# A change to a kernel

A Trainium2 kernel in Tile. Each change is traced through the code before it is run; then its result is given, and at the end why.

## The inputs

The reference program's inputs, by name, type and shape:

~~~text
x: float32 [16, 128, 128]
ctx_1024: float32 [16, 128, 128]
mask_Bx1xS2_ik1: int32 [16, 1, 128]
L0_attn_q_w: float32 [128, 128]
L0_attn_k_w: float32 [128, 128]
L0_attn_v_w: float32 [128, 128]
L0_attn_w1: float32 [32, 128]
L0_attn_w2: float32 [512, 32]
L0_attn_conv_w: float32 [512, 3]
L0_attn_bt_w: float32 [32, 128]
L0_attn_bt_b: float32 [32]
L0_attn_o_w: float32 [128, 256]
L0_attn_omega: float32 [1, 1, 1, 2]
L0_attn_phi: float32 [1, 1, 1, 2]
L0_xattn_Wq: float32 [128, 128]
L0_xattn_bq: float32 [128]
L0_xattn_Wk: float32 [128, 128]
L0_xattn_bk: float32 [128]
L0_xattn_Wv: float32 [128, 128]
L0_xattn_bv: float32 [128]
L0_xattn_Wo: float32 [128, 128]
L0_xattn_bo: float32 [128]
L0_xattn_g0: float32 [128]
L0_xattn_beta0: float32 [128]
L0_ffn_gate_w: float32 [8, 128]
L0_ffn_w_up: float32 [8, 384, 128]
L0_ffn_w_down: float32 [8, 128, 192]
L0_ffn_sg_gate: float32 [192, 128]
L0_ffn_sg_up: float32 [192, 128]
L0_ffn_sg_down: float32 [128, 192]
L1_attn_key: float32 [256, 2, 128]
L1_attn_value: float32 [256, 2, 128]
L1_attn_in_proj_weight: float32 [384, 128]
L1_attn_out_weight: float32 [128, 128]
L1_xattn_W: float32 [128, 256]
L1_xattn_b: float32 [128]
L1_ffn_W1: float32 [8, 128, 512]
L1_ffn_b1: float32 [8, 512]
L1_ffn_W2: float32 [8, 512, 128]
L1_ffn_b2: float32 [8, 128]
L1_ffn_Wr: float32 [128, 8]
L1_ffn_br: float32 [8]
~~~

## The kernel

This version passes the check below. Parts that the changes do not touch are left out, as marked.

~~~python
from contextlib import ExitStack
import concourse.bass as bass
import concourse.tile as tile
from concourse import mybir
from concourse.ap import dram_disjoint_views
from concourse.masks import make_identity
from concourse._compat import with_exitstack
F32 = mybir.dt.float32
I32 = mybir.dt.int32
U32 = mybir.dt.uint32
AF = mybir.ActivationFunctionType
ALU = mybir.AluOpType
AX = mybir.AxisListType
B, T, D = 16, 128, 128
N = B * T
H, HD, R = 16, 8, 2
C = 8
NC = T // C
G = 4
NG = B // G
E = 8
F0, HALF0 = 384, 192
F1 = 512
NEG = -1e30
EPS = 1e-5
NT0, NT1 = (2 * N + E * 127) // 128, (N + E * 127) // 128
ATT_SCALE = HD ** -0.5
X_SCALE = D ** -0.5
def bc(ap, axis, n):
    ap = ap.unsqueeze(axis)
    shape = list(ap.shape)
    shape[axis] = n
    return ap.to_broadcast(shape)
@with_exitstack
def tile_decoder(ctx: ExitStack, tc: tile.TileContext, a, out):
# ... lines 36 to 47 stand in the diff
        t = t[: shape[0], :n]
        if len(shape) == 3:
            t = t.rearrange("p (a b) -> p a b", a=shape[1])
        return t
    ident = const.tile([128, 128], F32, name="ident")
    make_identity(nc, ident)
    heads = const.tile([128, H], F32, name="heads")
    P.memset(heads, 1.0)
    P.affine_select(
        out=heads, in_=heads, pattern=[[-HD, H]], compare_op=ALU.is_ge, fill=0.0,
        base=0, channel_multiplier=1,
    )
    P.affine_select(
        out=heads, in_=heads, pattern=[[HD, H]], compare_op=ALU.is_ge, fill=0.0,
        base=HD - 1, channel_multiplier=-1,
    )
    experts_i = const.tile([128, E], I32, name="experts_i")
    P.iota(experts_i, pattern=[[1, E]], base=0, channel_multiplier=0)
# ... lines 66 to 71 left out
    eps_w = const.tile([128, 1], F32, name="eps_w")
    V.memset(eps_w, 1e-6)
    def load(name, shape, eng=None, pool=None):
        t = (pool or const).tile(shape, F32, name="sb_" + name)
        (eng or nc.sync).dma_start(out=t, in_=a[name])
        return t
    def load_row(name, n, eng=None, pool=None):
        t = (pool or const).tile([128, n], F32, name="sb_" + name)
        (eng or nc.scalar).dma_start(out=t, in_=a[name].partition_broadcast(128))
        return t
    dram = ctx.enter_context(tc.tile_pool(name="rows", bufs=1, space=bass.MemoryType.DRAM))
    xs0 = dram.tile([N, D], F32, name="xs0")
    ys0 = nc.dram_tensor("ys0", (2 * N, D), F32).ap()
    xs1 = dram.tile([N, D + 4], F32, name="xs1")
    before = const.tile([128, 128], F32, name="before")
    P.memset(before, 1.0)
    P.affine_select(
        out=before, in_=before, pattern=[[1, 128]], compare_op=ALU.is_gt, fill=0.0,
        base=0, channel_multiplier=-1,
# ... lines 91 to 93 left out
    lane_i = const.tile([128, 1], I32, name="lane_i")
    P.iota(lane_i, pattern=[[0, 1]], base=0, channel_multiplier=1)
    lane = const.tile([128, 1], F32, name="lane")
    V.tensor_copy(lane, lane_i)
    place_i = const.tile([128, B], I32, name="place_i")
    P.iota(place_i, pattern=[[T, B]], base=1, channel_multiplier=1)
    place = const.tile([128, B], F32, name="place")
    V.tensor_copy(place, place_i)
    across_i = const.tile([128, 128], I32, name="across_i")
    P.iota(across_i, pattern=[[1, 128]], base=0, channel_multiplier=0)
    across = const.tile([128, 128], F32, name="across")
    V.tensor_copy(across, across_i)
    number_i = const.tile([128, NT0], I32, name="number_i")
    P.iota(number_i, pattern=[[1, NT0]], base=0, channel_multiplier=0)
    number = const.tile([128, NT0], F32, name="number")
    V.tensor_copy(number, number_i)
    def layernorm(dst, src, uid, n=G, act=False):
        st = stat.tile([128, G, 6], F32, tag="st", name=f"st_{uid}")
        mv = stat.tile([128, G, 2], F32, tag="mv", name=f"mv_{uid}")
        for g in range(n):
            V.bn_stats(st[:, g, :], src[:, g, :])
            V.bn_aggr(mv[:, g, :], st[:, g, :])
        sd = stat.tile([128, G], F32, tag="sd", name=f"sd_{uid}")
        S.activation(sd[:, :n], mv[:, :n, 1], AF.Sqrt, bias=eps_ln)
        rs = stat.tile([128, G], F32, tag="rs", name=f"rs_{uid}")
        V.reciprocal(rs[:, :n], sd[:, :n])
        if act:
            nb = stat.tile([128, G], F32, tag="nb", name=f"nb_{uid}")
            V.scalar_tensor_tensor(nb[:, :n], mv[:, :n, 0], -1.0, rs[:, :n], ALU.mult, ALU.mult)
            for g in range(n):
                S.activation(
                    dst[:, g, :], src[:, g, :], AF.Identity, bias=nb[:, g : g + 1],
                    scale=rs[:, g : g + 1],
                )
            return
        for g in range(n):
            V.tensor_scalar(
                dst[:, g, :], src[:, g, :], mv[:, g, 0:1], rs[:, g : g + 1],
                ALU.subtract, ALU.mult,
            )
    def flip(dst, src, uid, eng=None):
        ps = bank([128, G, 128], f"fl_{uid}")
# ... lines 136 to 164 stand in the diff
        for i in range(3):
            nc.gpsimd.dma_start(
# ... lines 167 to 354 stand in the diff
    xbq, xbk = (load(f"x_b{k}", [D, 1], pool=late) for k in "qk")
    xbv, xbo, xg, xbeta = (load_row(f"x_{k}", D, pool=late) for k in ("bv", "bo", "g", "beta"))
    gw = load("m_gw", [D, E], pool=late)
    sup = late.tile([D, F0], F32, name="sup")
    nc.sync.dma_start(out=sup, in_=a["m_up"][:, E, :])
    sdn = late.tile([128, 2, D], F32, name="sdn")
# ... lines 361 to 474 stand in the diff
    f2b = fw.tile([128, D], F32, name="sb_f2_b")
    P.memset(f2b, 0.0)
    nc.scalar.dma_start(out=f2b[:E], in_=a["f2_b"])
    rw = load("r_w", [D, E], nc.scalar, pool=fw)
    rb = load_row("r_b", E, pool=fw)
    ipw = load("ip_w", [D, 3 * D], nc.scalar, pool=fw)
    opw = load("op_w", [D, D], nc.scalar, pool=fw)
    cw1 = load("c1_w", [D, D], nc.scalar, pool=fw)
    cw2 = load("c2_w", [D, D], nc.scalar, pool=fw)
    cb = load_row("c_b", D, pool=fw)
    def flat(t):
        return t.rearrange("p g t -> p (g t)")
    def groups(shape, tag, pool=None, bufs=NG):
        return [
            (pool or work).tile(shape, F32, tag=tag, bufs=bufs, name=f"{tag}_{i}_{g4}")
            for i in [next(count)] for g4 in range(NG)
        ]
    count = iter(range(1000))
    def flipped(x, nm):
        xt = groups([128, G, 128], "xt")
        for g4 in range(NG):
            flip(xt[g4], x[g4], f"{nm}_{g4}")
        return xt
    with tc.tile_pool(name="xatt", bufs=2, side="right") as xp:
# ... lines 499 to 502 left out
        for g4 in range(NG):
            mi = xp.tile([128, G, T], I32, tag="mi", name=f"mi_{g4}")
            nc.scalar.dma_start(
                out=mi, in_=a["mask"][g4 * G : (g4 + 1) * G].partition_broadcast(128)
# ... lines 507 to 509 left out
            cs = slice(g4 * 512, (g4 + 1) * 512)
            ps = bank([128, 512], f"pk_{g4}")
            PE.matmul(ps, lhsT=xwk, rhs=ctxT[:, cs], start=True, stop=True)
            S.activation(flat(kt[g4]), ps, AF.Identity, bias=xbk)
# ... lines 514 to 522 left out
        for g4 in range(NG):
# ... lines 524 to 527 left out
        mx = groups([128, G], "mx", xp)
        rs = groups([128, G], "rs", xp)
        for g4 in range(NG):
# ... lines 531 to 537 left out
        for g4 in range(NG):
# ... lines 539 to 541 left out
        for g4 in range(NG):
# ... lines 543 to 545 left out
        for g4 in range(NG):
            flip(wT[g4], sc[g4], f"wt_{g4}")
        oT = groups([128, G, T], "qx", xp)
        for g4 in range(NG):
# ... lines 550 to 554 left out
        for g4 in range(NG):
# ... lines 556 to 562 left out
        for g4 in range(NG):
# ... lines 564 to 568 left out
        for g4 in range(NG):
# ... lines 570 to 573 left out
        at = pool.tile([128, B, E], F32, bufs=1, name=f"at_{uid}")
# ... lines 575 to 580 left out
    def sort(pool, hots, NT, uid, weights=None):
        K = len(hots)
        def tile_(shape, name, dt=F32):
# ... lines 584 to 597 left out
        for k, sh in enumerate((1, 2, 4, 8)):
            s_, d_ = runs[k % 2], runs[1 - k % 2]
            V.tensor_tensor(d_[:, 8:, :], s_[:, 8:, :], s_[:, 8 - sh : 8 - sh + B, :], ALU.add)
        run = runs[0]
# ... lines 602 to 609 left out
        for k, sh in enumerate((1, 2, 4)):
            s_, d_ = ends[k % 2], ends[1 - k % 2]
            V.tensor_tensor(d_[:, 4:], s_[:, 4:], s_[:, 4 - sh : 4 - sh + E], ALU.add)
        end = ends[1][:, 4:]
# ... lines 614 to 620 left out
        base = tile_([128, E], "base")
# ... lines 622 to 676 left out
    with tc.tile_pool(name="mix", bufs=2, side="right") as mp:
        for g4 in range(NG):
# ... lines 679 to 682 left out
        acc = groups([128, G, D], "acc", mp)
        ps = bank([128, B, E], "plg")
        for b in range(B):
            PE.matmul(ps[:, b, :], lhsT=x2T[b // G][:, b % G, :], rhs=gw, start=True, stop=True)
        lg = mp.tile([128, B, E], F32, bufs=1, name="lg0")
# ... lines 688 to 699 left out
        _, ej_i, got = sort(mp, (hot1, hot2), NT0, "a", (p1, e2))
# ... lines 701 to 712 left out
        hid, turn = {}, iter(range(1000))
# ... lines 714 to 721 left out
        def down(key, ws, n):
            h1, h2 = hid.pop(key)
            py = bank([128, G, D], f"py_{key}")
            for k in range(n):
                ts = slice(k * 128, (k + 1) * 128)
# ... lines 727 to 729 left out
        def up_all(g4):
            pg, pu, pt = (bank([128, 512], f"p{n}_s{g4}") for n in ("g", "u", "t"))
# ... lines 732 to 760 left out
        def up(q):
# ... lines 762 to 765 left out
            xT_ = mp.tile([128, G, 128], F32, tag="xsT", name=f"xsa_{q}")
            S.copy(xT_[:, :n], ps[:, :n])
            pg, pu, pt = (bank([128, 512], f"p{m}_{q}") for m in ("g", "u", "t"))
# ... lines 769 to 788 left out
        for g4 in range(NG + 1):
# ... lines 790 to 807 left out
        x3 = groups([128, G, D], "xa", act)
        for g4 in range(NG):
# ... lines 810 to 817 left out
    with tc.tile_pool(name="batt", bufs=2, side="right") as bp:
# ... lines 819 to 823 left out
        ps = bank([128, 2, 128], "prep")
# ... lines 825 to 830 left out
        for g4 in range(NG):
# ... lines 832 to 852 left out
                pr = bp.tile([128, 8, B, B], F32, tag="pr", bufs=4, name=f"bpr_{k}_{j}")
# ... lines 854 to 858 left out
        def sums(k):
            ps = scs[k] = bank([128, 512], f"psc_{k}")
            for v in range(2):
                for c in range(4):
                    u = 2 * c + v
                    pr = prs[k, u // 4]
                    PE.matmul(
                        ps[32 * c : 32 * (c + 1), :],
                        lhsT=summed[:, v].rearrange("p a h -> p (a h)"),
                        rhs=pr[:, (u % 4) * 2 : (u % 4) * 2 + 2].rearrange("p t s u -> p (t s u)"),
                        start=(v == 0), stop=(v == 1),
                    )
            del prs[k, 0], prs[k, 1]
# ... lines 872 to 904 left out
        def project(k):
            pv = pvs.pop(k)
            ps = bank([128, 2, D], f"pob_{k}")
            for j in range(2):
                for u in range(B // 2):
                    PE.matmul(
                        ps[:, j, :],
                        lhsT=pv[:, u, j * 8 : (j + 1) * 8, :].rearrange("p t s -> p (t s)"),
                        rhs=opw, start=(u == 0), stop=False,
                    )
                t0 = k * PB + j * 8
                PE.matmul(
                    ps[:, j, :], lhsT=x3p[:, t0 : t0 + 8, :].rearrange("p t s -> p (t s)"),
                    rhs=ident, start=False, stop=True,
                )
            V.tensor_copy(x4[k // 2][:, (k % 2) * 2 : (k % 2) * 2 + 2, :], ps)
# ... lines 921 to 926 left out
        for g4 in range(NG):
            layernorm(x4[g4], x4[g4], f"x4_{g4}", act=True)
    with tc.tile_pool(name="last", bufs=2, side="right") as lp:
# ... lines 930 to 936 left out
        x5 = groups([128, G, D], "xa", act)
        for g4 in range(NG):
# ... lines 939 to 946 left out
        for g4 in range(NG):
            P.memset(x5w[g4][:, :, D:], 0.0)
        for g4 in range(NG):
            layernorm(x5[g4], yc[g4], f"x5_{g4}")
        x5T = flipped(x5, "x5")
        ps = bank([128, B, E], "plr")
        for b in range(B):
            PE.matmul(ps[:, b, :], lhsT=x5T[b // G][:, b % G, :], rhs=rw, start=True, stop=True)
        lg = lp.tile([128, B, E], F32, bufs=1, name="lg1")
# ... lines 956 to 963 left out
        for g4 in range(NG):
# ... lines 965 to 995 left out
            w1s[j] = lp.tile([128, F1], F32, tag="w1", bufs=6, name=f"w1_{j}")
# ... lines 997 to 1038 left out
                accs[q] = lp.tile([128, G, D], F32, tag="acc", name=f"acc_{q}")
# ... lines 1040 to 1095 left out
    sh = np.concatenate([f("L0_ffn_sg_gate"), f("L0_ffn_sg_up")], 0)[None]
    up = np.concatenate([f("L0_ffn_w_up"), sh], 0)
    up = np.concatenate([up[:, :128], up[:, 192:320], up[:, 128:192], up[:, 320:]], 1)
# ... lines 1099 to 1126 left out
~~~

## The check

Each version is built for the chip and then run in the instruction-level simulator with its race detector on. The run must end, and the outputs must be finite and agree with the reference within bounds. A version can fail by a data race, a semaphore race, a deadlock, NaN or inf, wrong values, a read of memory that it has not written, or a refusal by the build. The simulator fills memory that was never written with NaN and refuses most reads of bytes that still belong to an earlier tile. Tile gives a tile its slot at its first write; tiles of one tag take their slots in the order in which the code first writes them, while other ready work may be reordered; a deadlock over slots is found when the kernel is built. The race detector takes semaphore waits and drains, with what follows from them, as order. Queue order serves between TensorE's matmuls and transposes, except in the row-tile case below; on another engine it does not order a compute instruction's write after an earlier compute instruction's read, whatever the distance. It also counts as data races, when nothing orders them, two engines on one PSUM bank and 32-partition quadrant, reads included; two matmuls from different row tiles of one tiling mode into one bank and quadrant; and two Pool instructions in which different Q7 cores both read or both write the same 16 partitions, the cores being counted from each operand's start partition. A wait on an engine's compute instruction covers its earlier compute instructions. Most reads of SBUF or PSUM bytes last written under another tensor's name are refused, padding included.

## Change 1, to the kernel above

~~~diff
--- before.py
+++ after.py
@@ -36,12 +36,10 @@
     nc = tc.nc
     V, S, P, PE = nc.vector, nc.scalar, nc.gpsimd, nc.tensor
     const = ctx.enter_context(tc.tile_pool(name="const", bufs=1))
-    psum = ctx.enter_context(
-        tc.tile_pool(name="psum", bufs=8, space=bass.MemoryType.PSUM)
-    )
     stat = ctx.enter_context(tc.tile_pool(name="stat", bufs=4))
-    def bank(shape, name):
-        t = psum.tile([128, 512], F32, tag="bank", name=name)
+    psum = []
+    def bank(shape, name, tag="bank", bufs=8):
+        t = psum[-1].tile([128, 512], F32, tag=tag, bufs=bufs, name=name)
         n = 1
         for s in shape[1:]:
             n *= s
@@ -136,29 +134,45 @@
         for g in range(G):
             PE.transpose(ps[:, g, :], src[:, g, :], ident)
         (eng or S.copy)(dst, ps)
+    act = ctx.enter_context(tc.tile_pool(name="act", bufs=NG))
+    x1 = [act.tile([128, G, D], F32, tag="xa", name=f"x1_{g4}") for g4 in range(NG)]
     path = ExitStack()
+    psum.append(path.enter_context(tc.tile_pool(name="pps", bufs=1, space=bass.MemoryType.PSUM)))
     pw = path.enter_context(tc.tile_pool(name="path", bufs=1, side="right"))
-    xT = load("xT", [D, N], pool=pw)
+    ap = path.enter_context(tc.tile_pool(name="recur", bufs=2, side="right"))
+    CB = NC * G
+    xP = pw.tile([D, NG, 512], F32, name="xP")
     wqkb = load("wqkb", [D, 288], pool=pw)
     vw = load("vw", [D, D], nc.scalar, pool=pw)
     owT = load("owT", [D, R, D], nc.scalar, pool=pw)
-    vals = pw.tile([128, B, D], F32, name="vals")
-    for g4 in range(NG):
-        ps = bank([128, G, 128], f"psv_{g4}")
-        for g in range(G):
-            b = g4 * G + g
-            PE.matmul(ps[:, g, :], lhsT=xT[:, b * T : (b + 1) * T], rhs=vw, start=True, stop=True)
-        V.tensor_copy(vals[:, g4 * G : (g4 + 1) * G, :], ps)
-    qT, kT, pT_, dg = {}, {}, {}, {}
-    for hf in range(2):
-        for r in range(R):
-            for d_, n_ in ((qT, "qT"), (kT, "kT"), (pT_, "pT"), (dg, "dg")):
-                d_[hf, r] = pw.tile([128, 128, C], F32, name=f"{n_}_{hf}_{r}")
-    with tc.tile_pool(name="chunk", bufs=1, side="right") as cp, tc.tile_pool(
-        name="ctmp", bufs=2, side="right"
-    ) as ct:
-        btb = cp.tile([128, R * H], F32, name="btb")
-        nc.scalar.dma_start(out=btb, in_=a["bt_b"].partition_broadcast(128))
+    ws = [pw.tile([128, R, 512], F32, name=f"w_{u}") for u in range(NG)]
+    wbs = [pw.tile([128, R, 512], F32, name=f"wb_{u}") for u in range(NG)]
+    vals = [pw.tile([128, G, D], F32, name=f"vals_{u}") for u in range(NG)]
+    same = pw.tile([128, 128], F32, name="same")
+    V.tensor_copy(same.rearrange("p (h d) -> p h d", d=HD), bc(heads, 2, HD))
+    inner_i = pw.tile([128, 1], I32, name="inner_i")
+    V.tensor_scalar(inner_i, lane_i, HD - 1, None, ALU.bitwise_and)
+    inner = pw.tile([128, 1], F32, name="inner")
+    V.tensor_copy(inner, inner_i)
+    e8 = pw.tile([128, HD], F32, name="e8")
+    V.tensor_scalar(e8, number[:, :HD], inner, None, ALU.is_equal)
+    eye8 = pw.tile([128, HD, CB], F32, name="eye8")
+    V.tensor_copy(eye8, bc(e8, 2, CB))
+    after = pw.tile([128, C], F32, name="after")
+    V.tensor_scalar(after, number[:, :C], inner, NEG, ALU.is_gt, ALU.mult)
+    sel = pw.tile([128, C, H, C], F32, name="sel")
+    P.memset(sel, 0.0)
+    for i in range(C):
+        P.tensor_copy(sel[:, i, :, i], heads)
+    quarter = pw.tile([128, 4], F32, name="quarter")
+    V.tensor_reduce(quarter, heads.rearrange("p (j q) -> p q j", q=4), AX.X, ALU.add)
+    owm = pw.tile([128, R, 4, D], F32, name="owm")
+    for r in range(R):
+        P.tensor_tensor(owm[:, r], bc(owT[:, r, :], 1, 4), bc(quarter, 2, D), ALU.mult)
+    def directions(cp):
+        xT = [cp.tile([D, 512], F32, name=f"xT_{u}") for u in range(NG)]
+        for u in range(NG):
+            (nc.sync, nc.scalar)[u % 2].dma_start(out=xT[u], in_=a["xT"][:, u * 512 : (u + 1) * 512])
         w1 = load("w1T3", [D, 96], nc.scalar, pool=cp)
         w2c = load("w2T3", [96, 512], nc.scalar, pool=cp)
         cw = cp.tile([96, 512], F32, name="cw")
@@ -167,188 +181,375 @@
                 out=cw[32 * i : 32 * (i + 1), :],
                 in_=a["convT"][i, :].partition_broadcast(32),
             )
-        V.tensor_tensor(w2c, w2c, cw, ALU.mult)
+        btb = cp.tile([128, R * H], F32, name="btb")
+        nc.scalar.dma_start(out=btb, in_=a["bt_b"].partition_broadcast(128))
         om = cp.tile([128, R], F32, name="om")
         nc.scalar.dma_start(out=om, in_=a["omega"].partition_broadcast(128))
         ph = cp.tile([128, R], F32, name="ph")
         nc.scalar.dma_start(out=ph, in_=a["phi"].partition_broadcast(128))
-        pos_i = cp.tile([128, C], I32, name="pos_i")
-        P.iota(pos_i, pattern=[[1, C]], base=0, channel_multiplier=C)
-        V.tensor_scalar(pos_i, pos_i, T - 1, None, ALU.bitwise_and)
-        pos = cp.tile([128, C], F32, name="pos")
-        V.tensor_copy(pos, pos_i)
-        th = cp.tile([128, C, R], F32, name="th")
-        V.tensor_tensor(th, bc(pos, 2, R), bc(om, 1, C), ALU.mult)
-        V.tensor_tensor(th, th, bc(ph, 1, C), ALU.add)
+        V.tensor_tensor(w2c, w2c, cw, ALU.mult)
+        in4 = cp.tile([128, 4, 4, H], F32, name="in4")
+        P.memset(in4, 0.0)
+        for v in range(4):
+            P.tensor_copy(in4[:, v, v, :], heads)
+        out4 = cp.tile([64, 4, 128], F32, name="out4")
+        ps = bank([64, 4, 128], "pso4", "u", 1)
+        for v in range(4):
+            PE.transpose(ps[:, v, :], in4[:, v].rearrange("p a h -> p (a h)"), ident)
+        V.tensor_copy(out4, ps)
+        pos_i = cp.tile([128, C, NC], I32, name="pos_i")
+        P.iota(pos_i, pattern=[[1, C], [C, NC]], base=0, channel_multiplier=0)
+        pos = cp.tile([128, T], F32, name="pos")
+        V.tensor_copy(pos, pos_i.rearrange("p k c -> p (k c)"))
+        th = cp.tile([128, R, T], F32, name="th")
+        for r in range(R):
+            V.tensor_scalar(th[:, r], pos, om[:, r : r + 1], ph[:, r : r + 1], ALU.mult, ALU.add)
         trig = []
         two_pi = 6.283185307179586
         c1 = 6.28125
         c2 = 0.0019350051879882812
         c3 = two_pi - c1 - c2
-        for nm, quarter in (("cos", 0.25), ("sin", 0.0)):
-            n_ = cp.tile([128, C, R], F32, name="n_" + nm)
-            V.tensor_scalar(n_, th, 1.0 / two_pi, quarter, ALU.mult, ALU.add)
+        for nm, turn in (("cos", 0.25), ("sin", 0.0)):
+            n_ = cp.tile([128, R, T], F32, name="n_" + nm)
+            V.tensor_scalar(n_, th, 1.0 / two_pi, turn, ALU.mult, ALU.add)
             V.tensor_scalar(n_, n_, 12582912.0, None, ALU.add)
             V.tensor_scalar(n_, n_, 12582912.0, None, ALU.subtract)
-            y = cp.tile([128, C, R], F32, name="y_" + nm)
+            y = cp.tile([128, R, T], F32, name="y_" + nm)
             V.scalar_tensor_tensor(y, n_, -c1, th, ALU.mult, ALU.add)
             V.scalar_tensor_tensor(y, n_, -c2, y, ALU.mult, ALU.add)
             V.scalar_tensor_tensor(y, n_, -c3, y, ALU.mult, ALU.add)
-            if quarter:
+            if turn:
                 V.tensor_scalar(y, y, two_pi / 4, None, ALU.add)
             V.tensor_scalar(y, y, 3.141592, -3.141592, ALU.min, ALU.max)
             S.activation(y, y, AF.Sin)
             trig.append(y)
-        cos, sin = trig
-        eye8 = cp.tile([128, C, H, HD], F32, name="eye8")
-        V.memset(eye8, 0.0)
-        for d in range(HD):
-            V.memset(eye8[:, d, :, d], 1.0)
-        lr = cp.tile([96, B, T], F32, name="lr")
-        V.memset(lr[0:32, :, 0:2], 0.0)
-        V.memset(lr[32:64, :, 0:1], 0.0)
-        for g4 in range(NG):
-            ps = bank([96, G, T], f"pslr_{g4}")
-            PE.matmul(
-                ps.rearrange("p a b -> p (a b)"), lhsT=w1,
-                rhs=xT[:, g4 * 512 : (g4 + 1) * 512], start=True, stop=True,
-            )
-            for i in range(3):
-                sh = 2 - i
+        lr = cp.tile([96, NG, 512], F32, name="lr")
+        P.memset(lr[0:32, :, 0 : 64 + G], 0.0)
+        P.memset(lr[32:64, :, 0:G], 0.0)
+        def lowrank(u):
+            (V.tensor_copy if u % 2 else S.copy)(
+                xP[:, u].rearrange("p (k c b) -> p k c b", c=NC, b=G),
+                xT[u].rearrange("p (b c k) -> p k c b", c=NC, k=C),
+            )
+            ps = bank([96, 512], f"pslr_{u}", "l", 2)
+            PE.matmul(ps, lhsT=w1, rhs=xP[:, u], start=True, stop=True)
+            S.copy(lr[64:96, u], ps[64:96])
+            S.copy(lr[32:64, u, 64:], ps[32:64, :448])
+            S.copy(lr[32:64, u, G:64], ps[32:64, 448 : 512 - G])
+            S.copy(lr[0:32, u, 128:], ps[0:32, :384])
+            for k in range(2):
                 S.copy(
-                    lr[32 * i : 32 * (i + 1), g4 * G : (g4 + 1) * G, sh:T],
-                    ps[32 * i : 32 * (i + 1), :, 0 : T - sh],
-                )
-        lrf = lr.rearrange("p b t -> p (b t)")
-        for hf in range(2):
-            q = cp.tile([128, C, D], F32, tag="q", name=f"q_{hf}")
-            w = cp.tile([128, C, R, D], F32, tag="w", name=f"w_{hf}")
-            wb = cp.tile([128, C, R, D], F32, tag="wb", name=f"wb_{hf}")
-            bt = cp.tile([128, C, R * H], F32, tag="bt", name=f"bt_{hf}")
-            ss = cp.tile([128, C, R * H], F32, tag="ss", name=f"ss_{hf}")
-            sk = [cp.tile([128, C, D], F32, tag=f"sk{r}", name=f"sk_{hf}_{r}") for r in range(R)]
-            sp = [cp.tile([128, HD, H, HD], F32, tag=f"sp{r}", name=f"sp_{hf}_{r}") for r in range(R)]
-            qt = [cp.tile([128, C, D], F32, tag=f"qt{r}", name=f"qt_{hf}_{r}") for r in range(R)]
-            lg = [cp.tile([128, C, H, C], F32, tag=f"lg{r}", name=f"lg_{hf}_{r}") for r in range(R)]
-            for t in range(C):
-                cols = slice(hf * 1024 + t, (hf + 1) * 1024, C)
-                pa = bank([128, 288], f"pa_{hf}_{t}")
-                PE.matmul(pa, lhsT=xT[:, cols], rhs=wqkb, start=True, stop=True)
-                pb = bank([128, 512], f"pb_{hf}_{t}")
-                PE.matmul(pb, lhsT=lrf[:, cols], rhs=w2c, start=True, stop=True)
-                S.copy(q[:, t, :], pa[:, 0:128])
-                S.copy(sk[0][:, t, :], pa[:, 128:256])
-                V.tensor_copy(sk[1][:, t, :], pa[:, 128:256])
-                V.tensor_tensor(bt[:, t, :], pa[:, 256:288], btb, ALU.add)
-                wr = ct.tile([128, 2, R, D], F32, tag="wr", name=f"wr_{hf}_{t}")
-                S.activation(wr.rearrange("p a r d -> p (a r d)"), pb, AF.Silu)
-                P.tensor_tensor(wr[:, 0], wr[:, 0], bc(cos[:, t, :], 2, D), ALU.mult)
-                P.tensor_tensor(wr[:, 1], wr[:, 1], bc(sin[:, t, :], 2, D), ALU.mult)
-                V.tensor_tensor(w[:, t], wr[:, 0], wr[:, 1], ALU.add)
-                sq = ct.tile([128, R * D], F32, tag="sq", name=f"sq_{hf}_{t}")
-                S.activation(sq, w[:, t].rearrange("p r d -> p (r d)"), AF.Square)
-                V.tensor_reduce(
-                    ss[:, t, :], sq.rearrange("p (g d) -> p g d", d=HD), AX.X, ALU.add
-                )
-            S.activation(bt, bt, AF.Sigmoid)
-            V.tensor_scalar(bt, bt, 2.0, None, ALU.mult)
-            S.activation(ss, ss, AF.Sqrt, bias=eps_w)
-            V.reciprocal(ss, ss)
-            w_ = w.rearrange("p t r (h d) -> p (t r h) d", d=HD)
-            wb_ = wb.rearrange("p t r (h d) -> p (t r h) d", d=HD)
-            V.tensor_tensor(w_, w_, bc(ss.rearrange("p t g -> p (t g)"), 2, HD), ALU.mult)
-            P.tensor_tensor(wb_, w_, bc(bt.rearrange("p t g -> p (t g)"), 2, HD), ALU.mult)
+                    lr[0:32, u, k * 64 + G : (k + 1) * 64],
+                    ps[0:32, (6 + k) * 64 : (7 + k) * 64 - G],
+                )
+        def values_of(u):
+            ps = bank([128, G, 128], f"psv_{u}", "o", 1)
+            for g in range(G):
+                PE.matmul(
+                    ps[:, g, :], lhsT=xT[u][:, g * T : (g + 1) * T], rhs=vw, start=True, stop=True
+                )
+            S.copy(vals[u], ps)
+        def raw(u, sqs, w0s):
             for r in range(R):
-                P.memset(lg[r], NEG)
-            def heads_of(x):
-                return x.rearrange("p (h d) -> p h d", d=HD)
-            def against(t):
-                dots = []
+                sides = []
+                for side in range(2):
+                    ps = bank([128, 512], f"psw_{u}_{r}_{side}", "l", 2)
+                    c0 = (side * R + r) * D
+                    PE.matmul(ps, lhsT=w2c[:, c0 : c0 + D], rhs=lr[:, u], start=True, stop=True)
+                    sd = cp.tile([128, 512], F32, tag="side", bufs=4, name=f"sd_{u}_{r}_{side}")
+                    S.activation(sd, ps, AF.Silu)
+                    P.tensor_tensor(
+                        sd.rearrange("p (t b) -> p t b", b=G), sd.rearrange("p (t b) -> p t b", b=G),
+                        bc(trig[side][:, r], 2, G), ALU.mult,
+                    )
+                    sides.append(sd)
+                w0 = cp.tile([128, 512], F32, tag="w0", bufs=6, name=f"w0_{u}_{r}")
+                V.tensor_tensor(w0, *sides, ALU.add)
+                w0s[u, r] = w0
+        def squares(u, sqs, w0s):
+            for r in range(R):
+                sq = cp.tile([128, 512], F32, tag="sq", bufs=3, name=f"sq_{u}_{r}")
+                S.activation(sq, w0s[u, r], AF.Square)
+                sqs[u, r] = sq
+        def sums(u, sqs, sums_):
+            ps = bank([128, 4, 64], f"pss_{u}", "p", 1)
+            for k in range(4):
+                ts = slice(k * 128, (k + 1) * 128)
                 for r in range(R):
-                    uid = f"{hf}_{t}_{r}"
-                    wbt = bc(heads_of(wb[:, t, r, :]).rearrange("p h d -> p d h"), 3, HD)
-                    pr = ct.tile([128, HD, H, HD], F32, tag="pr", bufs=1, name=f"pr_{uid}")
-                    V.tensor_tensor(pr, sp[r], wbt, ALU.mult)
-                    s1 = ct.tile([128, H, HD], F32, tag="s1", name=f"s1_{uid}")
-                    V.tensor_reduce(s1, pr.rearrange("p d h e -> p h e d"), AX.X, ALU.add)
-                    pk = ct.tile([128, C, D], F32, tag="pr", bufs=1, name=f"pk_{uid}")
-                    V.tensor_tensor(pk[:, :t], sk[r][:, :t], bc(wb[:, t, r, :], 1, t), ALU.mult)
-                    s2 = ct.tile([128, C, H], F32, tag="s2", name=f"s2_{uid}")
-                    V.tensor_reduce(
-                        s2[:, :t].rearrange("p j h -> p (j h)"),
-                        pk[:, :t].rearrange("p j (h d) -> p (j h) d", d=HD), AX.X, ALU.add,
+                    PE.matmul(
+                        ps[:, k, r * H : (r + 1) * H], lhsT=sqs[u, r][:, ts], rhs=heads,
+                        start=True, stop=True,
                     )
-                    dots.append((s1, s2))
-                return dots
-            def steps(t, dots):
-                ups = []
-                for r in range(R):
-                    uid = f"{hf}_{t}_{r}"
-                    wt = heads_of(w[:, t, r, :])
-                    s1 = dots[r][0] if t else heads_of(wb[:, t, r, :])
-                    up = ct.tile([128, HD, H, HD], F32, tag="up", bufs=4, name=f"up_{uid}")
-                    P.tensor_tensor(
-                        up, bc(wt.rearrange("p h d -> p d h"), 3, HD), bc(s1, 1, HD), ALU.mult
+                PE.matmul(
+                    ps[:, k, 32:64], lhsT=xP[:, u, ts], rhs=wqkb[:, 256:288], start=True, stop=True
+                )
+            sb = cp.tile([128, 4, 64], F32, tag="sb", bufs=4, name=f"sb_{u}")
+            V.tensor_copy(sb[:, :, 0:32], ps[:, :, 0:32])
+            V.tensor_tensor(sb[:, :, 32:64], ps[:, :, 32:64], bc(btb, 1, 4), ALU.add)
+            sums_[u] = sb
+        def sigmoid(u, sums_):
+            S.activation(sums_[u][:, :, 32:64], sums_[u][:, :, 32:64], AF.Sigmoid)
+        def root(u, sums_):
+            S.activation(sums_[u][:, :, 0:32], sums_[u][:, :, 0:32], AF.Sqrt, bias=eps_w)
+        def spread(u, sums_, w0s):
+            sb = sums_[u]
+            V.reciprocal(sb[:, :, 0:32], sb[:, :, 0:32])
+            V.scalar_tensor_tensor(
+                sb[:, :, 32:64], sb[:, :, 32:64], 2.0, sb[:, :, 0:32], ALU.mult, ALU.mult
+            )
+            ps = bank([64, 4, 128], f"pst_{u}", "u", 1)
+            for k in range(4):
+                PE.matmul(ps[:, k, :], lhsT=sb[:, k, :], rhs=ident, start=True, stop=True)
+            sbT = cp.tile([64, 512], F32, tag="sbT", bufs=2, name=f"sbT_{u}")
+            S.copy(sbT, ps.rearrange("p k t -> p (k t)"))
+            for v in range(4):
+                pb = bank([128, 512], f"psb_{u}_{v}", "l", 2)
+                PE.matmul(pb, lhsT=out4[:, v, :], rhs=sbT, start=True, stop=True)
+                V.tensor_tensor((ws, wbs)[v // 2][u][:, v % 2], w0s[u, v % 2], pb, ALU.mult)
+        sqs, w0s, sums_ = {}, {}, {}
+        def steps(us):
+            out_ = []
+            for u in us:
+                out_ += [(lowrank, u), (raw, u, sqs, w0s)]
+            for u in us:
+                out_ += [(squares, u, sqs, w0s), (sums, u, sqs, sums_)]
+            out_ += [(sigmoid, u, sums_) for u in us] + [(root, u, sums_) for u in us]
+            out_ += [(spread, u, sums_, w0s) for u in us] + [(values_of, u) for u in us]
+            return out_
+        return steps
+    kTs, Xs, dgs = {}, {}, {}
+    def recursions(u):
+        X = [ap.tile([128, 2 * C, CB], F32, tag=f"X{r}", name=f"X_{u}_{r}") for r in range(R)]
+        K = [ap.tile([128, C - 1, CB], F32, tag=f"K{r}", bufs=1, name=f"K_{u}_{r}") for r in range(R)]
+        kT = [ap.tile([128, G, NC, C], F32, tag=f"kT{r}", name=f"kT_{u}_{r}") for r in range(R)]
+        dg = [ap.tile([128, C, CB], F32, tag=f"dg{r}", name=f"dg_{u}_{r}") for r in range(R)]
+        Xs[u], kTs[u], dgs[u] = X, kT, dg
+        raw = ap.tile([128, C, CB], F32, tag="raw", bufs=1, name=f"raw_{u}")
+        w = ws[u].rearrange("p r (k n) -> p r k n", n=CB)
+        wb = wbs[u].rearrange("p r (k n) -> p r k n", n=CB)
+        dots, pairs = {}, {}
+        def flat2(t):
+            return t.rearrange("p k n -> p (k n)")
+        def queries():
+            ps = bank([128, 512], f"psq_{u}", "s", 3)
+            PE.matmul(ps, lhsT=wqkb[:, 0:128], rhs=xP[:, u], start=True, stop=True)
+            for r in range(R):
+                S.mul(flat2(X[r][:, :C]), ps, ATT_SCALE)
+        def keys():
+            ps = bank([128, 512], f"psk_{u}", "s", 3)
+            PE.matmul(ps, lhsT=wqkb[:, 128:256], rhs=xP[:, u], start=True, stop=True)
+            S.copy(flat2(raw), ps)
+            for r in range(R):
+                S.copy(flat2(K[r]), ps[:, : (C - 1) * CB])
+                S.copy(kT[r][:, :, :, C - 1].rearrange("p b c -> p c b"),
+                       ps[:, (C - 1) * CB :].rearrange("p (c b) -> p c b", b=G))
+        def meet(r, j):
+            if j in (C - 1, C // 2 - 1):
+                pairs[r] = ap.tile([128, C, C // 2, CB], F32, tag="pairs", bufs=2, name=f"pr_{u}_{r}_{j}")
+            P.tensor_tensor(
+                pairs[r][:, j:C, j % 4, :], X[r][:, j:C, :], bc(raw[:, j, :], 1, C - j), ALU.mult
+            )
+            if j % 4:
+                return
+            ps = bank([128, 4, CB], f"psd_{u}_{r}_{j}", "s", 3)
+            for i in range(C - 1, j - 1, -1):
+                n = min(i - j + 1, 4)
+                PE.matmul(
+                    ps[:, :n].rearrange("p j n -> p (j n)"),
+                    lhsT=sel[:, i].rearrange("p h i -> p (h i)"),
+                    rhs=pairs[r][:, i, :n, :].rearrange("p j n -> p (j n)"),
+                    start=(i == C - 1), stop=(i == j),
+                )
+            V.tensor_tensor(dg[r][:, j : j + 4], ps, bc(after[:, j : j + 4], 2, CB), ALU.add)
+        def side(kind, r, s):
+            if kind == "q":
+                return X[r][:, s:C], X[r][:, s:C], C - s
+            if kind == "k":
+                return K[r][:, :s], K[r][:, :s], s
+            x = X[r][:, C:]
+            return (eye8 if s == C - 1 else x), x, C
+        def start(kind, r, s):
+            src, _, n = side(kind, r, s)
+            z = ap.tile([128, C, CB], F32, tag="z", bufs=4, name=f"z{kind}_{u}_{r}_{s}")
+            P.tensor_tensor(z[:, :n], src, bc(w[:, r, s, :], 1, n), ALU.mult)
+            ps = bank([128, C, CB], f"ps{kind}_{u}_{r}_{s}", "s", 3)
+            PE.matmul(flat2(ps[:, :n]), lhsT=same, rhs=flat2(z[:, :n]), start=True, stop=True)
+            dots[kind, r] = ps
+        def end(kind, r, s):
+            src, dst, n = side(kind, r, s)
+            ps = dots.pop((kind, r))
+            V.tensor_tensor(ps[:, :n], ps[:, :n], bc(wb[:, r, s, :], 1, n), ALU.mult)
+            if kind == "k" and s == C - 1:
+                V.tensor_tensor(
+                    kT[r][:, :, :, : C - 1].rearrange("p b c j -> p j c b"),
+                    src.rearrange("p j (c b) -> p j c b", b=G),
+                    ps[:, :n].rearrange("p j (c b) -> p j c b", b=G), ALU.subtract,
+                )
+            else:
+                V.tensor_tensor(dst, src, ps[:, :n], ALU.subtract)
+        todo = [(queries,), (keys,)]
+        live = []
+        for t in range(C):
+            for r in range(R):
+                for kind in "qik":
+                    s = t + 1 if kind == "k" else C - 1 - t
+                    if s == C:
+                        continue
+                    todo_ = []
+                    if len(live) == 2:
+                        todo_.append((end, *live.pop(0)))
+                    if kind == "q":
+                        todo_.append((meet, r, s))
+                    todo_.append((start, kind, r, s))
+                    live.append((kind, r, s))
+                    todo.append(todo_)
+        todo += [(end, *x) for x in live]
+        return todo
+    accT, ots, pts, lss, pls, qps = {}, {}, {}, {}, {}, {}
+    def chunks(cr):
+        def by_fours(ps, ws_, keys):
+            for g in range(G):
+                for j in range(4):
+                    js = slice(32 * j, 32 * (j + 1))
+                    PE.matmul(
+                        ps[js, g, : keys[g].shape[-1]],
+                        lhsT=ws_[js, g].rearrange("p q k -> p (q k)"),
+                        rhs=keys[g][js], start=True, stop=True,
                     )
-                    uk = None
-                    if t:
-                        uk = ct.tile([128, C, H, HD], F32, tag="up", bufs=4, name=f"uk_{uid}")
-                        P.tensor_tensor(uk[:, :t], bc(wt, 1, t), bc(dots[r][1][:, :t], 3, HD), ALU.mult)
-                    ups.append((up, uk))
-                return ups
-            def reflect(t, ups):
-                for r in range(R):
-                    up, uk = ups[r]
-                    V.tensor_tensor(sp[r], sp[r] if t else eye8, up, ALU.subtract)
-                    if t:
-                        V.tensor_tensor(
-                            sk[r][:, :t], sk[r][:, :t],
-                            uk[:, :t].rearrange("p j h d -> p j (h d)"), ALU.subtract,
-                        )
-            def ask(t):
-                prods = []
-                qh = heads_of(q[:, t, :]).rearrange("p h d -> p d h")
-                for r in range(R):
-                    uid = f"{hf}_{t}_{r}"
-                    pq = ct.tile([128, HD, H, HD], F32, tag="pq", bufs=4, name=f"pq_{uid}")
-                    P.tensor_tensor(pq, sp[r], bc(qh, 3, HD), ALU.mult)
-                    pl = ct.tile([128, C, D], F32, tag="pq", bufs=4, name=f"pl_{uid}")
-                    P.tensor_tensor(
-                        pl[:, : t + 1], sk[r][:, : t + 1], bc(q[:, t, :], 1, t + 1), ALU.mult
+        def blocks(g4, i, r):
+            if i % 4:
+                return
+            qp = qps[r] = cr.tile(
+                [128, 2, 4 * G, 4, C], F32, tag="qp", bufs=3, name=f"qp_{g4}_{i}_{r}"
+            )
+            for k in range(2):
+                src = Xs[g4][r][:, k * C : (k + 1) * C, i * G : (i + 4) * G]
+                V.tensor_tensor(
+                    qp[:, k], bc(src.rearrange("p s n -> p n s"), 2, 4),
+                    bc(bc(quarter, 1, 4 * G), 3, C), ALU.mult,
+                )
+        def scores(g4, i, r):
+            uid = f"{g4}_{r}_{i}"
+            n = C * i
+            blocks(g4, i, r)
+            kr = kTs[g4][r]
+            pl = pls[g4, i, r] = bank([128, G, T], f"psl_{uid}", "l", 2)
+            V.tensor_copy(
+                pl[:, :, n : n + C],
+                dgs[g4][r][:, :, i * G : (i + 1) * G].rearrange("p j b -> p b j"),
+            )
+            if not i:
+                return
+            keys = [kr[:, g].rearrange("p c k -> p (c k)")[:, :n] for g in range(G)]
+            cs = slice((i % 4) * G, (i % 4 + 1) * G)
+            by_fours(pl, qps[r][:, 0, cs], keys)
+            if i < NC - 1:
+                pu = bank([128, G, T], f"psu_{uid}", "u", 1)
+                by_fours(pu, qps[r][:, 1, cs], keys)
+                V.tensor_copy(kr[:, :, :i, :].rearrange("p g c k -> p g (c k)"), pu[:, :, :n])
+        def softmax(g4, i, r):
+            uid = f"{g4}_{r}_{i}"
+            m, n = C * (i + 1), 32 * (i // 4 + 1)
+            pl = pls.pop((g4, i, r))
+            ls = lss[g4, i, r] = cr.tile([128, G, T], F32, tag="ls", bufs=4, name=f"ls_{uid}")
+            mx = stat.tile([128, G], F32, tag="mx", name=f"mx_{uid}")
+            V.tensor_reduce(mx, pl[:, :, :m], AX.X, ALU.max, negate=True)
+            sm = stat.tile([128, G], F32, tag="sm", name=f"sm_{uid}")
+            for g in range(G):
+                S.activation(
+                    ls[:, g, :m], pl[:, g, :m], AF.Exp, bias=mx[:, g : g + 1],
+                    accum_out=sm[:, g : g + 1],
+                )
+            V.reciprocal(sm, sm)
+            if m < n:
+                P.memset(ls[:, :, m:n], 0.0)
+            P.tensor_tensor(ls[:, :, :m], ls[:, :, :m], bc(sm, 2, m), ALU.mult)
+        def values(g4, i, r):
+            uid = f"{g4}_{r}_{i}"
+            n = 32 * (i // 4 + 1)
+            ls = lss.pop((g4, i, r))
+            pp = bank([n, G, 128], f"psp_{uid}", "p", 1)
+            for g in range(G):
+                PE.transpose(pp[:, g, :], ls[:, g, :n], ident)
+            ks = slice((i % 4) * C, (i % 4 + 1) * C)
+            if i % 4 == 0:
+                pts[r] = cr.tile([128, G, H, 32], F32, tag="pt", name=f"pt_{uid}")
+            pt = pts[r]
+            S.copy(pt[:n, :, :, ks], pp.rearrange("p g (h k) -> p g h k", k=C))
+            if i % 4 != 3:
+                return
+            po = bank([128, G, 128], f"pso_{uid}", "o", 1)
+            for g in range(G):
+                for j in range(4):
+                    js = slice(32 * j, 32 * (j + 1))
+                    PE.matmul(
+                        po[js, g, :], lhsT=vals[g4][:n, g, js],
+                        rhs=pt[:n, g, 4 * j : 4 * (j + 1), :].rearrange("p h k -> p (h k)"),
+                        start=True, stop=True,
                     )
-                    prods.append((pq, pl))
-                return prods
-            def answer(t, prods):
-                for r in range(R):
-                    pq, pl = prods[r]
-                    V.tensor_reduce(
-                        heads_of(qt[r][:, t, :]), pq.rearrange("p d h e -> p h e d"), AX.X, ALU.add
+            ot = ots[r] = cr.tile([128, 4, G, 32], F32, tag="ot", bufs=3, name=f"ot_{uid}")
+            ev = S.copy if r else V.tensor_copy
+            ev(ot.rearrange("p q g k -> p g q k"), po.rearrange("p g (q k) -> p g q k", k=32))
+        def project(g4, i, r):
+            if i % 4 != 3 or r != R - 1:
+                return
+            py = bank([128, G, 32], f"psy_{g4}_{i}", "o", 1)
+            for r_ in range(R):
+                for q in range(4):
+                    PE.matmul(
+                        py.rearrange("p g k -> p (g k)"), lhsT=owm[:, r_, q, :],
+                        rhs=ots[r_][:, q].rearrange("p g k -> p (g k)"),
+                        start=(r_ == 0 and q == 0), stop=(r_ == R - 1 and q == 3),
                     )
-                    V.tensor_reduce(
-                        lg[r][:, : t + 1, :, t],
-                        pl[:, : t + 1].rearrange("p j (h d) -> p j h d", d=HD), AX.X, ALU.add,
-                    )
-            prods = None
-            for t in range(C):
-                dots = against(t) if t else None
-                ups = steps(t, dots)
-                if prods:
-                    answer(t - 1, prods)
-                reflect(t, ups)
-                prods = ask(t)
-            answer(C - 1, prods)
-            for r in range(R):
-                lgf = lg[r].rearrange("p j h i -> p j (h i)")
-                spf = sp[r].rearrange("p d h e -> p d (h e)")
-                for d_, src in ((qT, qt[r]), (kT, sk[r]), (pT_, spf), (dg, lgf)):
-                    for k0 in range(0, C, 4):
-                        ps = bank([128, 4, 128], f"pst_{hf}_{r}_{k0}")
-                        for k in range(4):
-                            PE.transpose(ps[:, k, :], src[:, k0 + k, :], ident)
-                        S.copy(
-                            d_[hf, r][:, :, k0 : k0 + 4].rearrange("p c k -> p k c"), ps
-                        )
-    act = ctx.enter_context(tc.tile_pool(name="act", bufs=NG))
+            if g4 not in accT:
+                accT[g4] = cr.tile([128, G, NC, C], F32, tag="accT", name=f"accT_{g4}")
+            acc = accT[g4]
+            res = xP[:, g4].rearrange("p (k c b) -> p b c k", c=NC, b=G)
+            V.tensor_tensor(
+                acc[:, :, i - 3 : i + 1], py.rearrange("p g (c k) -> p g c k", k=C),
+                res[:, :, i - 3 : i + 1], ALU.add,
+            )
+            if i == NC - 1:
+                pn = bank([128, G, D], f"psn_{g4}", "o", 1)
+                for g in range(G):
+                    PE.transpose(pn[:, g, :], acc[:, g].rearrange("p c k -> p (c k)"), ident)
+                layernorm(x1[g4], pn, f"x1_{g4}")
+        todo = [(g4, i, r) for g4 in range(NG) for i in range(NC) for r in range(R)]
+        stages = (scores, softmax, values, project)
+        out_ = []
+        for k in range(len(todo) + len(stages) - 1):
+            out_.append([
+                (fn, *todo[k - lag]) for lag, fn in enumerate(stages) if 0 <= k - lag < len(todo)
+            ])
+        return out_
+    def run(step):
+        if isinstance(step, list):
+            for x in step:
+                run(x)
+        else:
+            step[0](*step[1:])
+    def weave(one, other):
+        done = 0
+        for k, step in enumerate(one):
+            run(step)
+            upto = len(other) * (k + 1) // len(one)
+            for x in other[done:upto]:
+                run(x)
+            done = upto
+        if not one:
+            run(other)
+    with tc.tile_pool(name="chunk", bufs=1, side="right") as cp:
+        steps = directions(cp)
+        run(steps([0]))
+        weave(recursions(0), steps(range(1, NG)))
+    cr = path.enter_context(tc.tile_pool(name="cross", bufs=2, side="right"))
+    parts = chunks(cr)
+    each = NC * R
+    for u in range(NG):
+        last = u == NG - 1
+        weave(parts[u * each : None if last else (u + 1) * each], [] if last else recursions(u + 1))
+    path.close()
+    psum[:] = [ctx.enter_context(tc.tile_pool(name="psum", bufs=8, space=bass.MemoryType.PSUM))]
     late = ctx.enter_context(tc.tile_pool(name="late", bufs=1))
     ctxT = load("ctxT", [D, N], pool=late)
     xwq, xwk, xwv, xwo = (load(f"x_w{k}", [D, D], pool=late) for k in "qkvo")
@@ -361,114 +562,6 @@
     P.memset(sdn[:, 1], 0.0)
     nc.sync.dma_start(out=sdn[:, 0], in_=a["m_dn"][:, E, :])
     nc.sync.dma_start(out=sdn[64:128, 1], in_=a["m_dn2"][:, E, :])
-    x1 = [act.tile([128, G, D], F32, tag="xa", name=f"x1_{g4}") for g4 in range(NG)]
-    with tc.tile_pool(name="cross", bufs=2, side="right") as cr:
-        quarter = cr.tile([128, 4], F32, bufs=1, name="quarter")
-        V.tensor_reduce(quarter, heads.rearrange("p (j q) -> p q j", q=4), AX.X, ALU.add)
-        owm = cr.tile([128, R, 4, D], F32, bufs=1, name="owm")
-        for r in range(R):
-            V.tensor_tensor(owm[:, r], bc(owT[:, r, :], 1, 4), bc(quarter, 2, D), ALU.mult)
-        quarter_g = bc(bc(quarter, 1, G), 3, C)
-        def by_fours(ps, ws, keys):
-            for g in range(G):
-                for j in range(4):
-                    js = slice(32 * j, 32 * (j + 1))
-                    PE.matmul(
-                        ps[js, g, :], lhsT=ws[js, g].rearrange("p q k -> p (q k)"),
-                        rhs=keys[g][js], start=True, stop=True,
-                    )
-        def rows(t, g4, r):
-            gs = slice((g4 % 2) * G, (g4 % 2) * G + G)
-            return t[g4 // 2, r].rearrange("p (b c) k -> p b c k", c=NC)[:, gs]
-        accT, ots, pts, lss = {}, {}, {}, {}
-        def scores(g4, i, r):
-            uid = f"{g4}_{r}_{i}"
-            n = C * i
-            qr, kr, pr, dr = (rows(t, g4, r) for t in (qT, kT, pT_, dg))
-            ls = lss[g4, i, r] = cr.tile([128, G, T], F32, tag="ls", bufs=5, name=f"ls_{uid}")
-            P.tensor_copy(ls[:, :, n : n + C], dr[:, :, i, :])
-            if not i:
-                return
-            keys = [kr[:, g].rearrange("p c k -> p (c k)")[:, :n] for g in range(G)]
-            qb = cr.tile([128, G, 4, C], F32, tag="qb", name=f"qb_{uid}")
-            V.tensor_tensor(qb, bc(qr[:, :, i, :], 2, 4), quarter_g, ALU.mult)
-            pl = bank([128, G, n], f"psl_{uid}")
-            by_fours(pl, qb, keys)
-            S.copy(ls[:, :, :n], pl)
-            if i < NC - 1:
-                pb = cr.tile([128, G, 4, C], F32, tag="pb", name=f"pb_{uid}")
-                P.tensor_tensor(pb, bc(pr[:, :, i, :], 2, 4), quarter_g, ALU.mult)
-                pu = bank([128, G, n], f"psu_{uid}")
-                by_fours(pu, pb, keys)
-                V.tensor_copy(kr[:, :, :i, :].rearrange("p g c k -> p g (c k)"), pu)
-        def softmax(g4, i, r):
-            uid = f"{g4}_{r}_{i}"
-            m = C * (i + 1)
-            ls = lss[g4, i, r][:, :, :m]
-            mx = stat.tile([128, G], F32, tag="mx", name=f"mx_{uid}")
-            V.tensor_reduce(mx, ls, AX.X, ALU.max)
-            V.tensor_tensor(ls, ls, bc(mx, 2, m), ALU.subtract)
-            S.activation(ls, ls, AF.Exp, scale=ATT_SCALE)
-            sm = stat.tile([128, G], F32, tag="sm", name=f"sm_{uid}")
-            V.tensor_reduce(sm, ls, AX.X, ALU.add)
-            V.reciprocal(sm, sm)
-            P.tensor_tensor(ls, ls, bc(sm, 2, m), ALU.mult)
-        def values(g4, i, r):
-            uid = f"{g4}_{r}_{i}"
-            m = C * (i + 1)
-            ls = lss.pop((g4, i, r))
-            pp = bank([m, G, 128], f"psp_{uid}")
-            for g in range(G):
-                PE.transpose(pp[:, g, :], ls[:, g, :m], ident)
-            ks = slice((i % 4) * C, (i % 4 + 1) * C)
-            n = 32 * (i // 4 + 1)
-            if i % 4 == 0:
-                pts[r] = cr.tile([128, G, H, 32], F32, tag="pt", bufs=3, name=f"pt_{uid}")
-                P.memset(pts[r][n - 32 : n], 0.0)
-            pt = pts[r]
-            S.copy(pt[:m, :, :, ks], pp.rearrange("p g (h k) -> p g h k", k=C))
-            if i % 4 != 3:
-                return
-            po = bank([128, G, 128], f"pso_{uid}")
-            for g in range(G):
-                for j in range(4):
-                    js = slice(32 * j, 32 * (j + 1))
-                    PE.matmul(
-                        po[js, g, :], lhsT=vals[:n, g4 * G + g, js],
-                        rhs=pt[:n, g, 4 * j : 4 * (j + 1), :].rearrange("p h k -> p (h k)"),
-                        start=True, stop=True,
-                    )
-            ot = ots[r] = cr.tile([128, 4, G, 32], F32, tag="ot", bufs=3, name=f"ot_{uid}")
-            ev = S.copy if r else V.tensor_copy
-            ev(ot.rearrange("p q g k -> p g q k"), po.rearrange("p g (q k) -> p g q k", k=32))
-        def project(g4, i, r):
-            if i % 4 != 3 or r != R - 1:
-                return
-            py = bank([128, G, 32], f"psy_{g4}_{i}")
-            for r_ in range(R):
-                for q in range(4):
-                    PE.matmul(
-                        py.rearrange("p g k -> p (g k)"), lhsT=owm[:, r_, q, :],
-                        rhs=ots[r_][:, q].rearrange("p g k -> p (g k)"),
-                        start=(r_ == 0 and q == 0), stop=(r_ == R - 1 and q == 3),
-                    )
-            if g4 not in accT:
-                accT[g4] = cr.tile([128, G, T], F32, tag="accT", name=f"accT_{g4}")
-            acc, ts = accT[g4], slice((i - 3) * C, (i + 1) * C)
-            res = xT.rearrange("p (b t) -> p b t", t=T)[:, g4 * G : (g4 + 1) * G]
-            V.tensor_tensor(acc[:, :, ts], py, res[:, :, ts], ALU.add)
-            if i == NC - 1:
-                pn = bank([128, G, D], f"psn_{g4}")
-                for g in range(G):
-                    PE.transpose(pn[:, g, :], acc[:, g, :], ident)
-                layernorm(x1[g4], pn, f"x1_{g4}")
-        todo = [(g4, i, r) for g4 in range(NG) for i in range(NC) for r in range(R)]
-        stages = (scores, softmax, values, project)
-        for k in range(len(todo) + len(stages) - 1):
-            for lag, fn in enumerate(stages):
-                if 0 <= k - lag < len(todo):
-                    fn(*todo[k - lag])
-    path.close()
     work = ctx.enter_context(tc.tile_pool(name="work", bufs=2))
     fw = ctx.enter_context(tc.tile_pool(name="fw", bufs=1))
     f1b = load("f1_b", [128, E, F1 // 128], nc.scalar, pool=fw)
~~~

### Trace

1. Inventory, in diff order.
 - Hunk 1: `psum` becomes a list; `bank` gets `tag` and `bufs`.
 - Hunk 2: `act` and `x1` move up. Pools `pps`, `path` and `recur` open. `xT` becomes permuted `xP`, and constants `same`, `inner`, `e8`, `eye8`, `after`, `sel`, `quarter`, `owm` are built.
 - Hunk 3: `directions` (`lowrank`, `raw`, `squares`, `sums`, `spread`, `values_of`) works feature-major. `recursions` replaces the token-major loop. `chunks` takes logits into PSUM and interleaves through `weave`. A new 8-bank pool opens after `path.close()`.
 - Hunk 4: the old `cross` block goes.

2. PSUM space. Tags in `pps`: `l` 2, `u` 1, `p` 1, `o` 1, `s` 3, in all 8 banks. Every `bank` call before `path.close()` names a tag, so default `bufs=8` is never added there. The later pool takes its place in the list after the close. It fits exactly.

3. SBUF per partition, chunk phase.
 - `path`: 8192 + 1152 + 512 + 1024 + 16384 + 16384 + 8192 + 512 + 2048 + 4096 + 4096, plus small tiles: about 62.8 kB.
 - `recur`: X 16384, K 3584, kT 8192, dg 8192, raw 2048, pairs 16384, z 8192 = 62976.
 - `chunk`: xT 8192, w2c and cw 4096, lr 8192, side 8192, w0 12288, sq 6144, sb 4096, sbT 4096, trig tiles about 6.1 kB, in4/out4 3072, rest about 0.6 kB: about 65.1 kB.
 - `act` 16384 (tags `xa` and `xb`), `stat` about 2.2 kB, constants about 3.3 kB.
 - Sum about 212.7 kB against about 212,800 bytes, so almost nothing is free. `cross` needs 12288 + 8192 + 16384 + 6144 + 4096 = 47104, less than `chunk`.

4. Permutation. `xP` column = k*64 + c*4 + b for token t = 8c + k. `pos_i` has pattern `[[1, C], [C, NC]]`, value k + 8c in (k, c) order, which agrees. Is the convolution shift right? Shift 1: columns 64.. take `ps[:448]`; columns 4:64 take 448:508 (k=7 of chunk c-1); columns 0:4 are zero. Shift 2: 128.. take `:384`; k=0 takes 384:444, k=1 takes 448:508; zeros at 0:4 and 64:68 lie in `0 : 64 + G`. All 512 columns are written.

5. Pool `memset` on `lr[32:64]` starts at partition 32, so by operand start core 0 serves partitions 32-47, which core 2 serves for full-height operands. Is that a Pool race? No other Pool instruction touches the bytes of `lr`, and `lr[0:32]` is disjoint; the removed `P.memset(pts[r][n - 32 : n], 0.0)` stood beside full-height Pool work of other tiles, and that version passes. Later Pool work in `raw` follows PE's read of `lr`, which depends on both memsets. A small doubt stays.

6. Norm and beta. `sb` rows 0:32 are sums by (r,h), 32:64 beta. `out4` row (v,h) spreads to that head's 8 partitions. v=0,1 goes to `ws` as w0/norm; v=2,3 to `wbs` with 2·sigmoid/norm. `w0` has 6 slots: u=0 uses 2 and frees them in `spread`; u=1..3 needs exactly 6. `sq` 3 slots, drained by `sums` two at a time. `sb` holds 3 of 4. No cycle.

7. Reflection algebra. Old: x - w(wb·x); new: x - wb(w·x). Does swapping matter? wb is w times a scalar per token and head, so both equal x - β w(w·x). Queries go backwards: s=7 touches `X[:, 7:8]`, s=0 all eight; `meet` runs before `start("q", r, s)`, so q has H(s+1..i) applied, against raw key s. That equals the old dot. Side "i" ends as the transpose of the old product, S[k,d] at partition d, the old `pT_` layout. Keys: s=1..7 on `K[:, :s]`; the last `end` writes kT columns 0..6, and `keys` writes 7.

8. `live` delay. An `end` runs two starts later; the same kind and r recurs five or six starts later, so each start reads finished data. Banks of tag `s`: after the pop one is live, `meet` may add one and frees it on VectorE, `start` makes two. Three suffice. `z` is freed by its matmul.

9. `pairs` reads. Block j=4: slots 3,2,1,0 are written for i from 7,6,5,4 up; i=7 reads 4, i=6 3, i=5 2, i=4 1. Block j=0: i=7..3 read 4, i=2 3, i=1 2, i=0 1. All written. The i=7 matmul has `start` over four columns' groups, so later narrower ones add where bits are set. Columns 1..3 are not in the output of the `stop` matmul; the Trainium skill (PSUM page) says `last_mm` has no observable effect on hardware. `after` sets -1e30 where j > p%8, so causal masking holds.

10. `scores`. VectorE writes `pl[:, :, n:n+8]`, then matmuls with `start` write columns :n of the same bank. Is the diagonal lost? That skill page says only bits are cleared and bytes not written stay readable. No accumulation follows there. `by_fours` sends row tile j only to quadrant j, so no two row tiles share bank and quadrant. The V write, PE writes and later reads share one tile, so Tile orders them.

11. First, middle, last trips. i=0: no matmul, `pl` columns 0:8 only, `:m` is 8. i=5: n=40, `qp` index 4:8, keys updated from `pu`. i=15: n=120, m=128, no memset. `qp` covers four chunks; three slots serve r=0,1 and the next. `pl`: scores k+1, then softmax k, two live, two banks.

12. `softmax`: negated max as bias, scale already in `S.mul(..., ATT_SCALE)`; the mask gives exp 0. `m:n` is zeroed, so `pp` has n defined partitions and `pt[:n]` gets all 32 columns over four trips; the removed memset is no longer needed. `pt` two slots: (4,0) follows the last read of (3,0).

13. `weave`. `parts` has 131 entries; slices of 32, last open. The final trip gives `upto = len(other)`, so recursion u+1 is complete before scores(u+1). X, kT, dg of u+2 wait for u's reads, already issued. `vals` use unpermuted `xT`; `res` un-permutes `xP` for the residual. `x1` still takes the first four `xa` slots.

14. Legality. Pool operands are all SBUF. Each VectorE instruction has at most one PSUM input (`ps` with `wb`, `src` with `ps`). Outputs to PSUM are fp32. Patterns have at most three free dims. Hidden later lines that might use `psum` directly are not visible.

15. Weighing. No certain fault appears. The riskiest new access is the VectorE diagonal inside a bank later hit by `start=True` matmuls, closed by disjoint columns `: keys[g].shape[-1]` and bit-only clearing. Remaining risk lies in the Pool memset at partition 32 and unseen lines. The forecast is a pass.

Verdict before the run: it passes the check (chance of passing: 82 in 100).

### Result

The version passed the check. It also gave the right result on a Trainium2 chip.

## Why change 1 passed

A near version deadlocked:

~~~text
DeadlockException: Deadlock detected!
Tile pr_0_1_7_390 (needed by I-391, InstTensorTensor from kernel.py::349) is waiting for a slot of tag 'pairs' of pool 'recur' (bufs=1); all of that tag's slots are held by pr_0_0_7_339.
If the tiles on a line above must be live at the same time, raise bufs= for their tag or give some of them another tag.
  line 1216, in kernel: with tile.TileContext(nc) as tc:
~~~

From that version to this one:

~~~diff
--- before.py
+++ after.py
@@ -346,5 +346,5 @@
         def meet(r, j):
             if j in (C - 1, C // 2 - 1):
-                pairs[r] = ap.tile([128, C, C // 2, CB], F32, tag="pairs", bufs=1, name=f"pr_{u}_{r}_{j}")
+                pairs[r] = ap.tile([128, C, C // 2, CB], F32, tag="pairs", bufs=2, name=f"pr_{u}_{r}_{j}")
             P.tensor_tensor(
                 pairs[r][:, j:C, j % 4, :], X[r][:, j:C, :], bc(raw[:, j, :], 1, C - j), ALU.mult
~~~

The place that could most easily have broken is the slot count of tag `pairs`. `todo` visits both `r` values inside every `t`, and `meet` makes a new tile only at j = 7 and j = 3. Tile `pr_0_0_7` is filled over four trips, j = 7, 6, 5, 4, and the matmuls read it only at j = 4, after the `if j % 4: return` of the earlier trips. Between j = 7 and j = 6 of r = 0 stands `meet(1, 7)`, whose product is the first write of `pr_0_1_7`. So two tiles are live together.

With `bufs=2` each `r` has a slot. The next request, `pr_0_0_3`, comes after the j = 4 matmuls of r = 0, so it waits only on work already issued; `pr_0_1_3` does the same for r = 1.

With `bufs=1` the build stopped: `pr_0_1_7` waits while `pr_0_0_7` holds the only slot. The holder's remaining accesses come later in code order. Why the scheduler could not bring them all forward is not shown; the message gives only the wait and the holder. The rule, that tiles live at the same time need that many slots of their tag, comes from the message. The near version has no program to run on a chip.

The trace in hindsight. Steps 2, 3, 8 and 11 count banks, bytes and slots; step 9 proves that every `pairs` element read was written. No step asks how many `pairs` tiles are live at once. Step 3 only adds the tag's 16384 bytes, so the risk that the near version met stayed open, and step 15 ranks the PSUM diagonal as riskiest instead.

Recounted: `recur` 62976, `cross` 47104, 131 entries in `parts`, 2+1+1+1+3 = 8 banks; all agree. 

Step 5 rests partly on an inference from a removed memset; the pass and the correct chip result leave no fault there for this kernel. Step 15 names unseen lines as a remaining risk.

To carry over. When a change fills a tile over several loop trips and interleaves two such streams under one tag, count the tiles live between first write and last read, and compare with that tag's `bufs`.
